# A change to a kernel

A Trainium2 kernel in raw Bass. Each change is traced through the code before it is run; then its result is given, and at the end why.

## The inputs

From the reference program:

~~~python
kernel_name = 'mk_recurrent_d1_jaxref_r8_6560c7'
~~~

The reference program's inputs, by name, type and shape:

~~~text
L0_attn_x: float32 [8, 512, 128]
L0_attn_Wq: float32 [8, 128, 128]
L0_attn_bq: float32 [8, 128]
L0_attn_Wk: float32 [8, 128, 128]
L0_attn_bk: float32 [8, 128]
L0_attn_Wv: float32 [8, 128, 128]
L0_attn_bv: float32 [8, 128]
L0_attn_Wo: float32 [8, 128, 128]
L0_attn_bo: float32 [8, 128]
L0_attn_g1: float32 [8, 128]
L0_attn_be1: float32 [8, 128]
L0_attn_g2: float32 [8, 128]
L0_attn_be2: float32 [8, 128]
L0_attn_W1: float32 [8, 128, 512]
L0_attn_c1: float32 [8, 512]
L0_attn_W2: float32 [8, 512, 128]
L0_attn_c2: float32 [8, 128]
L0_attn_gf: float32 [128]
L0_attn_bef: float32 [128]
L0_ffn_ln_g: float32 [128]
L0_ffn_ln_b: float32 [128]
L0_ffn_bn_g: float32 [128]
L0_ffn_bn_b: float32 [128]
L0_ffn_bn_mean: float32 [128]
L0_ffn_bn_var: float32 [128]
L0_ffn_Wr: float32 [128, 8]
L0_ffn_br: float32 [8]
L0_ffn_W_down: float32 [8, 128, 64]
L0_ffn_b_down: float32 [8, 64]
L0_ffn_W_up: float32 [8, 64, 128]
L0_ffn_b_up: float32 [8, 128]
~~~

## The kernel

This version passes the check below. Parts that the changes do not touch are left out, as marked.

~~~python
import concourse.bass as bass
from concourse import mybir
from contextlib import ExitStack
P = 128
EPS = 1e-5
DEN_EPS = 1e-6
def build(nc, x, Wq, bq, Wk, bk, Wv, bv, Wo, bo, g1, be1, g2, be2, W1, c1, W2, c2, gf, bef,
          ln_g, ln_b, bn_g, bn_b, bn_mean, bn_var, Wr, br, W_down, b_down, W_up, b_up, out):
    F32 = mybir.dt.float32
    F32R = mybir.dt.float32r
    I32 = mybir.dt.int32
    ALU = mybir.AluOpType
    ACT = mybir.ActivationFunctionType
    AX = mybir.AxisListType
    SEQS, S, D = x.shape
    L = Wq.shape[0]
    F = W1.shape[2]
    FC = F // P
    DH = D // 16
    UNITS = L * SEQS
    TT = S // P
# ... lines 22 to 26 left out
    with ExitStack() as ctx:
        def sb(name, shape, dt=F32):
            return ctx.enter_context(nc.sbuf_tensor(name, shape, dt))
        def ps(name, shape):
            return ctx.enter_context(nc.psum_tensor(name, shape, F32))
# ... lines 32 to 43 left out
        z_fm = sb("z_fm", [P, 2, S])
# ... lines 45 to 51 left out
        raw_att = sb("raw_att", [P, 3, D])
        raw_wo = sb("raw_wo", [P, D])
        raw_w1 = sb("raw_w1", [P, F])
        raw_w2 = sb("raw_w2", [P, FC, D])
        raw_g = sb("raw_g", [P, 2, D])
        bias_bc = sb("bias_bc", [P, 3 * D + F])
# ... lines 58 to 66 left out
        w_qk = sb("w_qk", [P, 2 * D])
# ... lines 68 to 71 left out
        w2_use = sb("w2_use", [P, FC, D])
# ... lines 73 to 77 left out
        k_e = sb("k_e", [P, TT, D])
        k_phi = sb("k_phi", [P, TT, D])
        q_e = sb("q_e", [P, TT, D])
        q_elu = sb("q_elu", [P, TT, D])
        q_ks = sb("q_ks", [P, TT, D])
        g_sb = sb("g_sb", [P, P])
        blk = sb("blk", [P, P])
        kvo = sb("kvo", [P, P])
        den = sb("den", [P, HT])
        den_e = sb("den_e", [P, HT])
        rden = sb("rden", [P, HT])
        q_nt = sb("q_nt", [P, TT, D])
        q_n = sb("q_n", [P, S])
        res_att = sb("res_att", [P, 2, TT, D])
        res_ffn = sb("res_ffn", [P, 2, TT, D])
        h1 = sb("h1", [P, TT, D])
        h2 = sb("h2", [P, 2, TT, D])
        z1_tm = sb("z1_tm", [P, TT, D])
        z1_hi = sb("z1_hi", [P, S], F32R)
        z1_lo = sb("z1_lo", [P, S], F32R)
        hid = sb("hid", [P, FC, S])
        st = sb("st", [P, 3 * TT, 6])
        mv = sb("mv", [P, 3 * TT, 2])
        ln_v = sb("ln_v", [P, 3 * TT])
# ... lines 102 to 109 stand in the diff
        down_ps = ps("down_ps", [P, TT, D])
# ... lines 111 to 124 stand in the diff
            fin_in last_c fin_c fin_n out_sent""".split()
        s = {n: sem(n) for n in names}
        fin_gated, y_ready, expert_in = ([sem(f"{n}{w}") for w in range(SEQS)]
                                         for n in ("fin_gated", "y_ready", "expert_in"))
        LOADS_A, LOADS_B = 8 * 16, 8 * 16
# ... lines 130 to 140 stand in the diff
        def load_b(sp, l):
            sp.dma_start(raw_wo[:, :], Wo[l]).then_inc(s["raw_b"], 16)
            sp.dma_start(raw_w2[:, :, :], W2[l].rearrange("(j p) n -> p j n", p=P)).then_inc(s["raw_b"], 16)
            sp.dma_start(raw_g[:, 1, :], row(g1, l, P)).then_inc(s["raw_b"], 16)
            sp.dma_start(raw_rows[:, R_BO, :], row(bo, l, P)).then_inc(s["raw_b"], 16)
            sp.dma_start(raw_rows[:, R_BE1, :], row(be1, l, P)).then_inc(s["raw_b"], 16)
            sp.dma_start(raw_rows[:, R_C2, :], row(c2, l, P)).then_inc(s["raw_b"], 16)
            sp.dma_start(raw_g[:, 0, :], row(g2, l - 1, P)).then_inc(s["raw_b"], 16)
            sp.dma_start(raw_rows[:, R_BE2P, :], row(be2, l - 1, P)).then_inc(s["raw_b"], 16)
        def dve_affines(dve, l):
            if not isinstance(l, int) or l > 0:
                dve.wait_ge(s["xa_ps"], l)
                dve.wait_ge(s["xf_ps"], l)
            nc.vector.tensor_scalar(lv[:, :], layer_vecs[:, l, :], 1.0, None, ALU.mult).then_inc(s["aff_s"], 1)
            dve.wait_ge(s["aff_s"], l * 3 + 1)
            nc.vector.tensor_scalar(aff_att[:, :], centre[:, :], lv[:, V_G2P:V_G2P + 1], lv[:, V_BE2P:V_BE2P + 1],
                                    ALU.mult, ALU.add).then_inc(s["aff_s"], 1)
            nc.vector.tensor_scalar(aff_ffn[:, :], centre[:, :], lv[:, V_G1:V_G1 + 1], lv[:, V_BE1:V_BE1 + 1],
                                    ALU.mult, ALU.add).then_inc(s["aff_s"], 1)
        def pe_fold_att(pe, l):
            pe.wait_ge(s["raw_a"], l * LOADS_A)
            pe.wait_ge(s["aff_s"], l * 3 + 3)
            nc.tensor.matmul(t_ps[:, 0:3 * D], aff_att[:, :], raw_att[:, :, :].rearrange("p a d -> p (a d)"),
                             start=True, stop=True).then_inc(s["xa_ps"], 1)
        def pe_fold_w1(pe, l):
            nc.tensor.matmul(t_ps[:, :], aff_ffn[:, :], raw_w1[:, :], start=True, stop=True).then_inc(s["xf_ps"], 1)
        def dve_fold_att(dve, l):
            dve.wait_ge(s["xa_ps"], l + 1)
            dve.wait_ge(s["wv_ready"], l)
            nc.vector.scalar_tensor_tensor(fold_att[:, :], bias_bc[:, 0:3 * D], 1.0 / D, t_ps[:, 0:3 * D],
                                           ALU.mult, ALU.add).then_inc(s["fold_a"], 1)
        def dve_fold_w1(dve, l):
            dve.wait_ge(s["xf_ps"], l + 1)
            dve.wait_ge(s["w1_split"], l * 2)
            nc.vector.scalar_tensor_tensor(fold_w1[:, :], bias_bc[:, 3 * D:3 * D + F], 1.0 / D, t_ps[:, :],
                                           ALU.mult, ALU.add).then_inc(s["fold_f"], 1)
        def act_w1_hi(act, l):
            act.wait_ge(s["fold_f"], l)
            act.wait_ge(s["up"], l * SEQS * FC)
# ... lines 180 to 184 left out
        def pe_fold_att_first(pe):
            pe.wait_ge(s["const_ready"], CONSTS_EARLY)
            pe.wait_ge(s["raw_a0"], 3 * 16)
            nc.tensor.matmul(up_ps[1][:, 0:3 * D], centre[:, :], raw_att[:, :, :].rearrange("p a d -> p (a d)"),
                             start=True, stop=False)
            pe.wait_ge(s["raw_b0"], 3 * 16)
            nc.tensor.matmul(up_ps[1][:, 0:3 * D], mean_f32[0:1, :], b_row[0:1, 0:3 * D],
                             start=False, stop=True).then_inc(s["xa_ps"], 1)
        def dve_fold_att_first(dve):
            dve.wait_ge(s["xa_ps"], 1)
            nc.vector.tensor_copy(w_qk[:, :], up_ps[1][:, 0:2 * D]).then_inc(s["qk_ready"], 1)
            nc.vector.tensor_copy(w_v[:, :], up_ps[1][:, 2 * D:3 * D]).then_inc(s["wv_ready"], 1)
        def pe_fold_w1_first(pe):
            pe.wait_ge(s["raw_w0"], 2 * 16)
            pe.wait_ge(s["aff_s"], 3)
            nc.tensor.matmul(up_ps[0][:, :], aff_ffn[:, :], raw_w1[:, :], start=True, stop=False)
            nc.tensor.matmul(up_ps[0][:, :], mean_f32[0:1, :], b_row[0:1, 3 * D:3 * D + F],
                             start=False, stop=True).then_inc(s["xf_ps"], 1)
        def dve_split_w1_first(dve):
            dve.wait_ge(s["xf_ps"], 1)
            nc.vector.tensor_copy(w1_hi[:, :], up_ps[0][:, :]).then_inc(s["w1_split"], 1)
            dve.wait_ge(s["w1_split"], 1)
            nc.vector.tensor_tensor(w1_lo[:, :], up_ps[0][:, :], w1_hi[:, :].bitcast(F32),
                                    ALU.subtract).then_inc(s["w1_split"], 1)
        def pool_rows(pool, l):
            if isinstance(l, int) and l == 0:
                pool.wait_ge(s["raw_r0"], 4 * 16)
            else:
                pool.wait_ge(s["raw_b"], l * LOADS_B)
            nc.gpsimd.tensor_tensor(row_sum[:, 0, :], raw_rows[:, R_BE2P, :], raw_rows[:, R_BO, :], ALU.add).then_inc(s["row_s"], 1)
            nc.gpsimd.tensor_tensor(row_sum[:, 1, :], raw_rows[:, R_BE1, :], raw_rows[:, R_C2, :], ALU.add).then_inc(s["row_s"], 1)
# ... lines 216 to 223 stand in the diff
            pool.wait_ge(s["kv_ps_s"], l * SEQS)
            pool.sem_inc(s["pool_waited"], 1)
            nc.gpsimd.tensor_copy(w_v[:, :], fold_att[:, 2 * D:3 * D]).then_inc(s["wv_ready"], 1)
        def pool_wo(pool, l):
            pool.wait_ge(s["kvo_ps_s"], l * SEQS)
            pool.sem_inc(s["pool_waited"], 1)
            nc.gpsimd.tensor_copy(w_o[:, :], raw_wo[:, :]).then_inc(s["wo_ready"], 1)
        def pool_att_rows(pool, l):
            pool.wait_ge(s["t2m"], l * SEQS)
            pool.sem_inc(s["pool_waited"], 1)
            nc.gpsimd.tensor_copy(g_att[:, :], raw_g[:, 0, :]).then_inc(s["gatt_ready"], 1)
            nc.gpsimd.tensor_tensor(att_row[:, :], row_sum[:, 0, :], raw_g[:, 0, :], ALU.subtract).then_inc(s["gatt_ready"], 1)
        def pool_ffn_rows(pool, l, in_use):
            if in_use:
                pool.wait_ge(s["t1m"], l * SEQS)
            pool.sem_inc(s["pool_waited"], 1)
            nc.gpsimd.tensor_copy(g_ffn[:, :], raw_g[:, 1, :]).then_inc(s["gffn_ready"], 1)
            nc.gpsimd.tensor_tensor(ffn_row[:, :], row_sum[:, 1, :], raw_g[:, 1, :], ALU.subtract).then_inc(s["gffn_ready"], 1)
        def pool_w2(pool, l, in_use):
            if in_use:
                pool.wait_ge(s["down"], l * SEQS)
# ... lines 245 to 279 left out
        group_of = {b: g for g, (b0, b1) in enumerate(STATS_GROUPS) for b in range(b0, b1)}
# ... lines 281 to 291 left out
        def act_rstd_x(act, g):
# ... lines 293 to 296 left out
            nc.scalar.activation(r_x[:, i0:i1], ln_x[:, i0:i1], ACT.Exp, scale=-0.5).then_inc(s["r_x_ready"], 1)
# ... lines 298 to 309 left out
        def act_xz(act, b):
            act.wait_ge(s["shift_x_s"], group_of[b] + 1)
            for t in range(TT):
                i = b * TT + t
                nc.scalar.activation(z_tm[:, b, t, :], x_tm[:, b, t, :], ACT.Identity, scale=r_x[:, i:i + 1],
# ... lines 315 to 320 left out
        def act_rstd_xn(act):
# ... lines 322 to 324 left out
            nc.scalar.activation(r_xn[:, :], ln_x[:, :], ACT.Exp, scale=-0.5).then_inc(s["r_xn_ready"], 1)
# ... lines 326 to 351 left out
        def pe_zf_transpose(pe, b):
            pe.wait_ge(s["zf"], zf_job(b) * TT + TT)
            for t in range(TT):
                last = nc.tensor.transpose(t_ps[:, t * P:(t + 1) * P], zf_tm[:, t, :], ident[:, :])
            last.then_inc(s["zf_ps"], 1)
        def act_zf_fm(act, b):
# ... lines 358 to 362 left out
            nc.scalar.activation(to, t_ps[:, :], ACT.Identity, scale=ffn_cols[:, C_LN_G:C_LN_G + 1],
# ... lines 364 to 367 left out
        def pe_ffn_cols(pe):
            pe.wait_ge(s["ffn_vec_in"], 6 * 16)
            nc.tensor.transpose(t_ps[:, 0:6], ffn_rows[0:6, :], ident[0:6, 0:6]).then_inc(s["ffn_cols_ps"], 1)
        def dve_cols(dve):
            dve.wait_ge(s["cols_ps"], 1)
            for i, (v, first, scale) in enumerate(((V_G1, 0, 1.0), (V_BE1, 0, 1.0 / D), (V_G2P, 1, 1.0), (V_BE2P, 1, 1.0 / D))):
                nc.vector.tensor_scalar(layer_vecs[:, first:first + L, v:v + 1],
                                        down_flat[:, i * L:(i + 1) * L].rearrange("p (v l) -> p l v", l=L), scale, None,
# ... lines 376 to 379 left out
        def dve_ffn_cols(dve):
            dve.wait_ge(s["ffn_cols_ps"], 1)
            nc.vector.tensor_copy(ffn_cols[:, 0:6], t_ps[:, 0:6]).then_inc(s["ffn_cols_ready"], 1)
        def act_bn_rstd(act):
# ... lines 384 to 386 left out
            nc.scalar.activation(bn_v[:, 1:2], bn_v[:, 0:1], ACT.Exp, scale=-0.5).then_inc(s["bn_rstd"], 1)
# ... lines 388 to 398 left out
        def pe_logits(pe):
            pe.wait_ge(s["bn_chain"], 3)
            pe.wait_ge(s["row_in"], 32)
            nc.tensor.matmul(t_ps[0:SEQS, 0:E], z_bn[:, :], wr_sb[:, :], start=True, stop=True).then_inc(s["logit_ps"], 1)
# ... lines 403 to 406 left out
        def pe_gate_bc(pe):
            pe.wait_ge(s["gate_diag"], 1)
            nc.tensor.matmul(t_ps[:, 0:SEQS], ones[0:SEQS, :], gate_d[:, :], start=True, stop=True).then_inc(s["gate_ps"], 1)
        def dve_logits(dve):
            lgs = s["logit"]
            dve.wait_ge(s["logit_ps"], 1)
            nc.vector.tensor_tensor(lg[:, :], t_ps[0:SEQS, 0:E], br_bc[:, :], ALU.add).then_inc(lgs, 1)
# ... lines 414 to 417 left out
        def dve_route(dve):
            lgs = s["logit"]
            dve.wait_ge(s["softmax_e"], 1)
            nc.vector.reciprocal(r_cols[:, 3:4], r_cols[:, 1:2]).then_inc(lgs, 1)
            dve.wait_ge(lgs, 4)
            nc.vector.tensor_scalar(lg_e[:, :], lg_e[:, :], r_cols[:, 3:4], None, ALU.mult).then_inc(lgs, 1)
            dve.wait_ge(lgs, 5)
            nc.vector.reduce_max(r_cols[:, 4:5], lg_e[:, :], AX.X).then_inc(lgs, 1)
            dve.wait_ge(lgs, 6)
            nc.vector.tensor_scalar(gate_d[:, :], ident[0:SEQS, 0:SEQS], r_cols[:, 4:5], None, ALU.mult).then_inc(s["gate_diag"], 1)
            nc.vector.tensor_scalar(lg[:, :], lg_e[:, :], r_cols[:, 4:5], None, ALU.is_equal).then_inc(lgs, 1)
            dve.wait_ge(lgs, 7)
            nc.vector.tensor_tensor(lg[:, :], lg[:, :], expert_m8[:, :], ALU.mult).then_inc(lgs, 1)
            dve.wait_ge(lgs, 8)
            nc.vector.tensor_reduce(r_cols[:, 5:6], lg[:, :], AX.X, ALU.min).then_inc(lgs, 1)
            dve.wait_ge(lgs, 9)
            nc.vector.tensor_scalar(expert_i[:, :], r_cols[:, 5:6], float(E), None, ALU.add).then_inc(s["routed"], 1)
        def dve_gate_bc(dve):
            dve.wait_ge(s["gate_ps"], 1)
            nc.vector.tensor_copy(gate_bc[:, :], t_ps[:, 0:SEQS]).then_inc(s["gate_bc_ready"], 1)
            nc.vector.tensor_scalar(half_gate[:, :], t_ps[:, 0:SEQS], 0.5, None, ALU.mult).then_inc(s["gate_bc_ready"], 1)
# ... lines 439 to 453 stand in the diff
            elif i == 2:
                pe.wait_ge(s["e_hid_s"], 2)
            elif i == 3:
                pe.wait_ge(s["gate_a"], 2)
            else:
                pe.wait_ge(s["e_hid_s"], i - 1)
            nc.tensor.matmul(e_down_bank[i][0:HID, :], ew_down[:, w, :], zf_fm[:, w, :], start=True, stop=True).then_inc(s["e_down"], 1)
        def act_expert_relu(act, i):
            w = EXPERTS[i]
            act.wait_ge(s["e_down"], i + 1)
            if i >= 2:
                act.wait_ge(s["e_up"], i - 1)
            nc.scalar.activation(e_hid[0:HID, i % 2, :], e_down_bank[i][0:HID, :], ACT.Relu,
                                 bias=eb_down[:, w:w + 1]).then_inc(s["e_hid_s"], 1)
        def pe_expert_up(pe, i):
            w = EXPERTS[i]
            pe.wait_ge(s["e_hid_s"], i + 1)
            if i == 0:
                pe.wait_ge(s["const_ready"], CONSTS)
                pe.wait_ge(s["h1_s"], UNITS)
            elif i == 2:
                pe.wait_ge(s["z1lo_s"], UNITS)
            elif i == 3:
                pe.wait_ge(s["gelu"], (UNITS - 1) * FC + 3)
            elif i == 4:
                pe.wait_ge(s["gelu"], (UNITS - 1) * FC + 2)
            elif i == 5:
                pe.wait_ge(s["gelu"], UNITS * FC)
# ... lines 482 to 485 left out
            for t in range(TT):
                last = nc.tensor.matmul(e_up_bank[i][:, t, :], e_hid[:, i % 2, t * P:(t + 1) * P], ew_up[:, w, :],
                                        start=True, stop=True)
            last.then_inc(s["e_up"], 1)
        def act_expert_tanh(act, i):
# ... lines 491 to 494 left out
            nc.scalar.activation(gate_tm[:, w, :, :], e_up_bank[i], ACT.Tanh,
                                 scale=half_gate[:, w:w + 1]).then_inc(s["gate_t"], 1)
        def dve_expert_gate(dve, i):
            w = EXPERTS[i]
            dve.wait_ge(s["gate_t"], i + 1)
            nc.vector.scalar_tensor_tensor(gate_tm[:, w, :, :], gate_tm[:, w, :, :], 1.0, e_up_bank[i],
                                           ALU.add, ALU.mult).then_inc(s["gate_a"], 1)
        def act_expert_silu(act, i):
            w = EXPERTS[i]
            act.wait_ge(s["e_up"], i + 1)
            nc.scalar.activation(gate_tm[:, w, :, :], e_up_bank[i], ACT.Silu,
                                 scale=gate_bc[:, w:w + 1]).then_inc(s["gated"], 1)
        def is_unit(u):
            return not isinstance(u, int) or 0 <= u < UNITS
        def is_final(u):
            return isinstance(u, int) and UNITS - SEQS <= u < UNITS
        def after_first(u):
            return not isinstance(u, int) or u > 0
        def is_layer(l):
            return not isinstance(l, int) or l < L
        def cols8(ln1, ln2, fin):
            used = [i for i, on in enumerate((ln1, ln2, fin)) if on]
            return slice(used[0] * TT, used[-1] * TT + TT)
        def tile(flat, t):
            return flat[:, t * P:(t + 1) * P]
        def z_ready(engine, u):
            if isinstance(u, int) and u < SEQS:
                engine.wait_ge(s["xz"], TT * (u + 1))
            else:
                engine.wait_ge(s["z2n"], TT * (u - SEQS + 1))
        def pe_state_transpose(pe, u, b):
            z_ready(pe, u)
# ... lines 527 to 547 stand in the diff
                pe.wait_ge(s["kvo_sb"], u)
            for t in range(TT):
                last = nc.tensor.matmul(G_PS, z_tm[:, b, t, :], k_phi[:, t, :], start=(t == 0), stop=(t == TT - 1))
            last.then_inc(s["g_ps_s"], 1)
        def pe_kv_ksum(pe, u):
            pe.wait_ge(s["g_sb_s"], u + 1)
            if after_first(u):
                pe.wait_ge(s["q_ks_s"], u)
            nc.tensor.matmul(KV_PS[:, 0, :], w_v[:, :], g_sb[:, :], start=True, stop=True)
            nc.tensor.matmul(KV_PS[:, 1, :], mean_f32[:, :], g_sb[:, :], start=True, stop=True).then_inc(s["kv_ps_s"], 1)
        def pe_kvo(pe, u):
            pe.wait_ge(s["blk_s"], u + 1)
            nc.tensor.matmul(KVO_PS, blk[:, :], w_o[:, :], start=True, stop=True).then_inc(s["kvo_ps_s"], 1)
        def pe_qn_transpose(pe, u):
            pe.wait_ge(s["qn"], u + 1)
            if is_unit(u - 2):
                pe.wait_ge(s["gelu"], (u - 2) * FC + 2)
            for t in range(TT):
                last = nc.tensor.transpose(tile(up_ps[1], t), q_nt[:, t, :], ident[:, :])
            last.then_inc(s["qn_ps"], 1)
        def pe_att(pe, u):
            pe.wait_ge(s["qn_fm"], u + 1)
            pe.wait_ge(s["kvo_sb"], u + 1)
            if after_first(u):
                pe.wait_ge(s["h1_s"], u)
            for t in range(TT):
                last = nc.tensor.matmul(att_ps[:, t, :], tile(q_n, t), kvo[:, :], start=True, stop=True)
            last.then_inc(s["att_done"], 1)
        def pe_z1_transpose(pe, u, state_copies):
            pe.wait_ge(s["z1n"], TT * (u + 1))
            pe.wait_ge(s["zfm"], state_copies)
# ... lines 579 to 585 stand in the diff
                if after_first(u):
                    pe.wait_ge(s["gelu"], u * FC)
            for j in chunks:
                if j == 1:
# ... lines 590 to 595 stand in the diff
                nc.tensor.matmul(up_bank[j], w_hi, z1_hi[:, :], start=True, stop=False)
                nc.tensor.matmul(up_bank[j], w_lo, z1_hi[:, :], start=False, stop=False)
                nc.tensor.matmul(up_bank[j], w_hi, z1_lo[:, :], start=False, stop=True).then_inc(s["up"], 1)
        def pe_down(pe, u, tiles):
            pe.wait_ge(s["gelu"], u * FC + FC)
            if after_first(u):
                pe.wait_ge(s["h2_s"], u)
            for t in tiles:
                for j in range(FC):
                    last = nc.tensor.matmul(down_ps[:, t, :], hid[:, j, t * P:(t + 1) * P], w2_use[:, j, :],
                                            start=(j == 0), stop=(j == FC - 1))
            if tiles[-1] == TT - 1:
                last.then_inc(s["down"], 1)
        def stages(l, b):
            p = l * SEQS + b
            return p, is_unit(p), is_unit(p - 1), is_unit(p - 2), is_unit(p - 3), is_unit(p + 1), is_unit(p + 2)
        ZF_TILES = {2: (0, 1), 6: (2, 3)}
        def in_layers(l, first, last):
            return first <= l <= last if isinstance(l, int) else True
        def pe_bank_job(pe, l, b, p):
            if isinstance(l, int) and l == 0 and b == 2:
                pe.wait_ge(s["zfm"], p + 2)
                pe_ffn_cols(pe)
                return s["ffn_cols_ready"], 1
            if isinstance(l, int) and l == 0 and b in (6, 7):
                w = 0 if b == 6 else SEQS - 1
                pe.wait_ge(s["zfm"], p + 2)
                pe_zf_transpose(pe, w)
                return s["zf_fm_s"], zf_job(w) + 1
            if in_layers(l, 1, L - 2) and b == SEQS - 1:
                pe.wait_ge(s["zfm"], p + 2)
                pe_zf_transpose(pe, l)
                return s["zf_fm_s"], zf_job(l) + 1
            if in_layers(l, 0, L - 2) and b == 4:
                pe.wait_ge(s["zfm"], p + 2)
                pe_fold_att(pe, l + 1)
                return s["fold_a"], l + 1
            if in_layers(l, 0, L - 2) and b == 5:
                pe.wait_ge(s["zfm"], p + 2)
                pe_fold_w1(pe, l + 1)
                return s["fold_f"], l + 1
            if isinstance(l, int) and l == L - 1 and b in (1, 3):
                pe.wait_ge(s["zfm"], p + 2)
                if b == 1:
                    pe_logits(pe)
                    return s["logit"], 1
                pe_gate_bc(pe)
                return s["gate_bc_ready"], 2
            return None
        def pe_period(pe, l, b, between=None):
            p, att, ln1, ffn, ln2, proj, state = stages(l, b)
            keys = p + 1 if att else UNITS
            if ffn:
                if b == 2:
                    pe.wait_ge(s["w1_split"], l * 2 + 2)
                pe_up(pe, p - 2, keys, (0,))
            if att:
                pe_kz(pe, p, b)
            if ffn:
                pe_up(pe, p - 2, keys, (1, 2, 3))
            if att:
                if b == 0:
                    pe.wait_ge(s["wv_ready"], l + 1)
                pe_kv_ksum(pe, p)
            read = pe_bank_job(pe, l, b, p)
# ... lines 661 to 668 stand in the diff
                if b == 2:
                    pe.wait_ge(s["w2_ready"], l + 1)
                pe_down(pe, p - 2, (0, 1))
            if att:
                if b == 0:
                    pe.wait_ge(s["wo_ready"], l + 1)
                pe_kvo(pe, p)
            if ffn:
                pe_down(pe, p - 2, (2,))
            if ln1:
                if read:
                    pe.wait_ge(*read)
                pe_z1_transpose(pe, p - 1, p + 2 if state or not isinstance(p, int) else UNITS)
            if att:
                pe_qn_transpose(pe, p)
            if ffn:
                pe_down(pe, p - 2, (3,))
            if att:
                pe_att(pe, p)
            if state:
                if ln1:
                    pe.wait_ge(s["z1lo_s"], p)
                pe_state_transpose(pe, p + 2, (b + 2) % SEQS)
        def act_gelu(act, u, chunks):
            if after_first(u):
                act.wait_ge(s["down"], u)
            for j in chunks:
                act.wait_ge(s["up"], u * FC + j + 1)
                nc.scalar.activation(hid[:, j, :], up_bank[j], ACT.Gelu).then_inc(s["gelu"], 1)
        def act_rstd(act, p, ln1, ln2, fin):
            c = cols8(ln1, ln2, fin)
            if ln1:
                act.wait_ge(s["mv1_s"], TT * p)
            if ln2:
                act.wait_ge(s["mv2_s"], TT * (p - 2))
            if fin:
                act.wait_ge(s["mv3_s"], TT * (p - 3 - UNITS + SEQS))
            if after_first(p - 1):
                act.wait_ge(s["rstd_s"], p - 1)
                if is_unit(p - 2):
                    act.wait_ge(s["shift_s"], p - 1)
            nc.scalar.activation(ln_v[:, c], mv[:, c, 1], ACT.Ln, bias=eps_col[:, :]).then_inc(s["lnv_s"], 1)
            act.wait_ge(s["lnv_s"], p)
            if is_unit(p - 4):
                act.wait_ge(s["z2n"], TT * (p - 3))
            if isinstance(p, int) and is_final(p - 5):
# ... lines 715 to 731 stand in the diff
            act.wait_ge(s["qn_ps"], u + 1)
            if after_first(u):
                act.wait_ge(s["att_done"], u)
            nc.scalar.activation(q_n[:, :], up_ps[1][:, :], ACT.Identity).then_inc(s["qn_fm"], 1)
        def act_z1_hi(act, u):
            act.wait_ge(s["t1_ps"], u + 1)
            if after_first(u):
                act.wait_ge(s["up"], u * FC)
                act.wait_ge(s["z1lo_s"], u)
            nc.scalar.activation(z1_hi[:, :], t_ps[:, :], ACT.Identity).then_inc(s["z1hi_s"], 1)
        def act_norm2(act, p, b):
            act.wait_ge(s["shift_s"], p)
            for t in range(TT):
                i = TT + t
                nc.scalar.activation(z_tm[:, b, t, :], h2[:, b % 2, t, :], ACT.Identity, scale=rstd[:, i:i + 1],
                                     bias=shift[:, i:i + 1]).then_inc(s["z2n"], 1)
# ... lines 748 to 755 stand in the diff
            fin = isinstance(p, int) and is_final(p - 4)
            if ffn:
                act_gelu(act, p - 2, range(FC))
                if b == 1 and in_layers(l, 1, L - 1):
                    act_w1_hi(act, l)
                nc.scalar.preload_act_table_set("natural_log_exp_and_others")
            if ln1 or ln2 or fin:
                act_rstd(act, p, ln1, ln2, fin)
            if proj:
                act_k_exp(act, p + 1)
            if in_layers(l, 1, L - 2) and b == SEQS - 1 and is_unit(p):
                act_zf_fm(act, l)
            if behind_keys:
                behind_keys()
            if proj:
                act_q_exp(act, p + 1)
            if ln1:
                act_z1_hi(act, p - 1)
            if att:
                act_qn_copy(act, p)
            if is_unit(p - 1):
# ... lines 777 to 783 left out
        def dve_h1(dve, u, half):
            dve.wait_ge(s["att_done"], u + 1)
            dve.wait_ge(s["t2m"], u + 1)
            if after_first(u):
                dve.wait_ge(s["z1n"], TT * u)
            nc.vector.tensor_tensor(h1[:, :, :], att_ps[:, :, :], res_att[:, half, :, :], ALU.add).then_inc(s["h1_s"], 1)
        def dve_h2(dve, u, b):
            dve.wait_ge(s["down"], u + 1)
            dve.wait_ge(s["t1m"], u + 1)
            if after_first(u) and after_first(u - 1):
# ... lines 794 to 804 left out
        def dve_shift(dve, p, ln1, ln2, fin):
# ... lines 806 to 809 left out
            if is_unit(p - 4):
                dve.wait_ge(s["z2n"], TT * (p - 3))
            nc.vector.tensor_scalar(shift[:, c], m_r[:, c], -1.0, 1.0, ALU.mult, ALU.add).then_inc(s["shift_s"], 1)
        def dve_norm1(dve, p, u):
            dve.wait_ge(s["shift_s"], p)
            if after_first(u):
# ... lines 816 to 820 left out
        def dve_z1_lo(dve, u):
            dve.wait_ge(s["z1hi_s"], u + 1)
            nc.vector.tensor_tensor(z1_lo[:, :], t_ps[:, :], z1_hi[:, :].bitcast(F32), ALU.subtract).then_inc(s["z1lo_s"], 1)
        def pool_res_att(pool, u, b):
            z_ready(pool, u)
            if after_first(u) and after_first(u - 1):
# ... lines 827 to 832 left out
        def pool_res_ffn(pool, u, b):
            if after_first(u) and after_first(u - 1):
# ... lines 835 to 841 left out
        def pool_period(pool, l, b):
            p = l * SEQS + b
            in_use = not isinstance(l, int) or l > 0
            if b == 0 and is_unit(p):
# ... lines 846 to 848 left out
            if is_unit(p):
                pool_res_att(pool, p, b)
            if b == 0 and is_unit(p) and in_use:
# ... lines 852 to 854 left out
            if b == 2 and is_unit(p):
# ... lines 856 to 858 left out
            if is_unit(p - 2):
                pool_res_ffn(pool, p - 2, (b - 2) % SEQS)
            if b == 0 and is_unit(p) and in_use:
                pool_wo(pool, l)
            if b == 2 and is_unit(p) and in_use:
# ... lines 864 to 869 left out
        def dve_blocks(dve, u):
            dve.wait_ge(s["kv_ps_s"], u + 1)
            if after_first(u):
# ... lines 873 to 877 left out
        def dve_q_ks(dve, u):
            dve.wait_ge(s["kv_ps_s"], u + 1)
            dve.wait_ge(s["q_elu_s"], u + 1)
            if after_first(u):
                dve.wait_ge(s["den_s"], u)
            nc.vector.scalar_tensor_tensor(q_ks[:, :, :], q_elu[:, :, :], 1.0, KV_PS[:, 1:2, :].to_broadcast([P, TT, D]),
                                           ALU.add, ALU.mult).then_inc(s["q_ks_s"], 1)
        def dve_den(dve, u):
            dve.wait_ge(s["q_ks_s"], u + 1)
            if after_first(u):
                dve.wait_ge(s["den_e_s"], u)
            nc.vector.tensor_reduce(den[:, :], q_ks[:, :, :].rearrange("p t (h d) -> p (t h) d", d=DH), AX.X,
                                    ALU.add).then_inc(s["den_s"], 1)
        def dve_rden(dve, u):
            dve.wait_ge(s["den_s"], u + 1)
            if after_first(u):
                dve.wait_ge(s["rden_s"], u)
            nc.vector.tensor_scalar(den_e[:, :], den[:, :], DEN_EPS, None, ALU.add).then_inc(s["den_e_s"], 1)
            dve.wait_ge(s["den_e_s"], u + 1)
            if after_first(u):
                dve.wait_ge(s["qn"], u)
            nc.vector.reciprocal(rden[:, :], den_e[:, :]).then_inc(s["rden_s"], 1)
        def dve_q_n(dve, u):
            dve.wait_ge(s["rden_s"], u + 1)
            if after_first(u):
                dve.wait_ge(s["qn_ps"], u)
            heads = "p t (h d) -> p (t h) d"
            nc.vector.scalar_tensor_tensor(q_nt[:, :, :].rearrange(heads, d=DH), q_elu[:, :, :].rearrange(heads, d=DH), 1.0,
                                           rden[:, :].unsqueeze(2).to_broadcast([P, HT, DH]),
                                           ALU.add, ALU.mult).then_inc(s["qn"], 1)
        def dve_k_floor(dve, u):
            dve.wait_ge(s["kexp"], u + 1)
# ... lines 910 to 924 stand in the diff
            dve.wait_ge(s["rstd_s"], p)
            if w == 0:
                dve.wait_ge(s["fin_in"], 4 * 16)
            else:
                dve.wait_ge(s["z2n"], TT * (FIRST_LAST + w))
            for t in range(TT):
                nc.vector.scalar_tensor_tensor(last_t[:, t, :], h2[:, w % 2, t, :], mv[:, TT + t, 0:1], fin_bc[:, 0, :],
                                               ALU.subtract, ALU.mult).then_inc(s["last_c"], 1)
            dve.wait_ge(s["last_c"], TT * (w + 1))
            for t in range(TT):
                nc.vector.scalar_tensor_tensor(z_tm[:, w, t, :], last_t[:, t, :], rstd[:, TT + t:TT + t + 1], fin_bc[:, 1, :],
                                               ALU.mult, ALU.add).then_inc(s["z2n"], 1)
        def dve_final_affine(dve, p, w):
            dve.wait_ge(s["rstd_s"], p)
            if w > 0:
                dve.wait_ge(s["fin_n"], TT * w)
            for t in range(TT):
                nc.vector.scalar_tensor_tensor(fin_t[:, t, :], z_tm[:, w, t, :], mv[:, 2 * TT + t, 0:1], fin_bc[:, 2, :],
                                               ALU.subtract, ALU.mult).then_inc(s["fin_c"], 1)
            dve.wait_ge(s["fin_c"], TT * (w + 1))
            for t in range(TT):
# ... lines 946 to 963 left out
        def dve_period(dve, l, b, early=None, between=None, gap=None):
# ... lines 965 to 997 left out
            last = isinstance(p, int) and is_final(p - 3)
            if ln1 or (ln2 and not last):
                dve_shift(dve, p, ln1, ln2 and not last, False)
# ... lines 1001 to 1009 left out
            if proj:
                dve_k_phi(dve, p + 1)
            if last:
                dve_last_affine(dve, p, p - 3 - FIRST_LAST)
            if ffn:
                dve_h2(dve, p - 2, b)
            if b == 1 and in_layers(l, 1, L - 1):
                dve_w1_lo(dve, l)
            if in_layers(l, 1, L - 2) and b in ZF_TILES and is_unit(p):
                dve_zf(dve, l, ZF_TILES[b])
            if proj:
                dve_q_elu(dve, p + 1)
            if fin:
                dve_final_affine(dve, p, w)
            if ffn:
                dve_stats_of(dve, h2[:, b % 2], TT, s["h2_s"], p - 1, "st2_s")
            if b == 3 and is_layer(l + 1):
                dve_affines(dve, l + 1)
        with nc.Block() as block:
            @block.sync
            def _(sp):
                def load_x(b0, b1):
# ... lines 1032 to 1038 stand in the diff
                sp.dma_start(raw_rows[:, R_C2, :], row(c2, 0, P)).then_inc(s["raw_r0"], 16)
                for i, v in enumerate((g1, be1, g2, be2)):
                    sp.dma_start(vec_rows[i * L:(i + 1) * L, :], v).then_inc(s["vec_in"], 16)
                sp.dma_start(b_row[:, 3 * D:3 * D + F], c1[0:1, :]).then_inc(s["raw_w0"], 16)
                load_x(2, 4)
                load_x(4, 6)
                sp.dma_start(raw_w2[:, :, :], W2[0].rearrange("(j p) n -> p j n", p=P)).then_inc(s["raw_w20"], 16)
                load_x(6, 8)
                for i, v in enumerate((ln_g, ln_b, bn_g, bn_b, bn_mean, bn_var)):
                    sp.dma_start(ffn_rows[i:i + 1, :], v.rearrange("(a n) -> a n", a=1)).then_inc(s["ffn_vec_in"], 16)
                sp.wait_ge(s["xa_ps"], 1)
                sp.wait_ge(s["xf_ps"], 1)
                load_a(sp, 1)
                sp.wait_ge(s["wo_ready"], 1)
                sp.wait_ge(s["w2_ready"], 1)
                load_b(sp, 1)
                sp.dma_start(wr_sb[:, :], Wr).then_inc(s["row_in"], 16)
                sp.dma_start(br_bc[:, :], br.rearrange("(a n) -> a n", a=1).to_broadcast([SEQS, E])).then_inc(s["row_in"], 16)
                for i, v in enumerate((g2, be2)):
                    sp.dma_start(fin_bc[:, i, :], row(v, L - 1, P)).then_inc(s["fin_in"], 16)
                for i, v in enumerate((gf, bef)):
                    sp.dma_start(fin_bc[:, 2 + i, :], v.rearrange("(a n) -> a n", a=1).to_broadcast([P, D])).then_inc(s["fin_in"], 16)
# ... lines 1061 to 1129 left out
            def _(pe):
# ... lines 1131 to 1140 left out
                        pe_period(pe, l, b)
                for b in range(SEQS):
                    pe_period(pe, L - 1, b)
                last = UNITS - 1
                pe_up(pe, last - 1, UNITS, range(FC))
                pe_expert_down(pe, 0)
                pe_expert_down(pe, 1)
                pe_down(pe, last - 1, (0, 1))
                pe_expert_up(pe, 0)
                pe_down(pe, last - 1, (2,))
                pe_z1_transpose(pe, last, UNITS)
                pe_expert_up(pe, 1)
                pe_down(pe, last - 1, (3,))
                pe_up(pe, last, UNITS, range(FC))
                pe_down(pe, last, range(TT))
                pe_expert_down(pe, 2)
                pe_expert_down(pe, 3)
                for i in range(2, SEQS):
                    pe_expert_up(pe, i)
                    if i + 2 < SEQS:
                        pe_expert_down(pe, i + 2)
# ... lines 1162 to 1168 stand in the diff
                act.dma_start(raw_g[:, 1, :], row(g1, 0, P)).then_inc(s["raw_r0"], 16)
                act.wait_ge(s["const_ready"], CONSTS_EARLY)
                act_rstd_x(act, 0)
                act_rstd_x(act, 1)
                act_state_copy(act, 0, 0)
                act_period(act, -1, SEQS - 1, None, lambda: act_rstd_x(act, 2))
                act_period(act, 0, 0, lambda: act_rstd_x(act, 3), lambda: act_xz(act, 2))
                act_period(act, 0, 1, None, lambda: act_xz(act, 3))
                def second(b, then):
                    act_xz(act, b)
                    then(act)
                act_period(act, 0, 2, None, lambda: second(4, lambda a: act_rstd_x(a, 4)))
                act_period(act, 0, 3, None, lambda: second(5, act_bn_rstd))
                act_period(act, 0, 4, None, lambda: second(6, act_rstd_xn))
                act_period(act, 0, 5, None, lambda: act_xz(act, 7))
                act_period(act, 0, 6, None, lambda: act_zf_fm(act, 0))
                act_period(act, 0, 7, None, lambda: act_zf_fm(act, SEQS - 1))
                with act.Fori(1, L - 1) as l:
                    for b in range(SEQS):
                        act_period(act, l, b)
                act_period(act, L - 1, 0)
# ... lines 1190 to 1193 left out
                p = UNITS
                act_gelu(act, p - 2, range(FC))
# ... lines 1196 to 1203 left out
                act_gelu(act, p - 1, range(FC))
# ... lines 1205 to 1221 left out
            def _(dve):
# ... lines 1223 to 1262 left out
                p, last = UNITS, UNITS - 1
                dve_h1(dve, last, last % 2)
# ... lines 1265 to 1270 left out
                dve_norm1(dve, p, last)
                dve_last_affine(dve, p, 5)
                dve_z1_lo(dve, last)
# ... lines 1274 to 1299 left out
NAMES = ("x", "Wq", "bq", "Wk", "bk", "Wv", "bv", "Wo", "bo", "g1", "be1", "g2", "be2", "W1", "c1", "W2", "c2",
# ... lines 1301 to 1317 left out
~~~

## The check

Each version is built for the chip and then run in the instruction-level simulator with its race detector on. The run must end, and the outputs must be finite and agree with the reference within bounds. A version can fail by a data race, a semaphore race, a deadlock, NaN or inf, wrong values, a read of memory that it has not written, or a refusal by the build. The simulator fills memory that was never written with NaN and refuses most reads of bytes that still belong to an earlier tile.

## Change 1, to the kernel above

~~~diff
--- before.py
+++ after.py
@@ -102,8 +102,8 @@
         rstd = sb("rstd", [P, 3 * TT])
         m_r = sb("m_r", [P, 3 * TT])
         shift = sb("shift", [P, 3 * TT])
-        q_ps = ps("q_ps", [P, TT, D])
-        k_ps = ps("k_ps", [P, TT, D])
+        kq_ps = ps("kq_ps", [P, TT, 2, D])
+        k_ps, q_ps = kq_ps[:, :, 0, :], kq_ps[:, :, 1, :]
         small_ps = ps("small_ps", [P, 4, P])
         G_PS, KV_PS, KVO_PS = small_ps[:, 0, :], small_ps[:, 1:3, :], small_ps[:, 3, :]
         up_ps = [ps(f"up_ps{i}", [P, S]) for i in range(2)]
@@ -111,14 +111,14 @@
         att_ps = ps("att_ps", [P, TT, D])
         t_ps = ps("t_ps", [P, S])
         down_flat = down_ps[:, :, :].rearrange("p t d -> p (t d)")
-        q_flat = q_ps[:, :, :].rearrange("p t d -> p (t d)")
+        kq_bank = tuple(kq_ps[:, 2 * i:2 * i + 2, :, :].rearrange("p t w d -> p (t w d)") for i in range(2))
         names = """const_ready raw_a0 raw_b0 raw_w0 raw_r0 raw_wo0 raw_w20 vec_in ffn_vec_in row_in cols_ps cols_ready lv_ready ffn_cols_ps ffn_cols_ready
             bn_stats stats ln_x_s r_x_ready r_x_sq v_xn_ready r_xn_ready r_f_ready mr_x_s shift_x_s
             xz ln_xn_s zf zf_ps zf_fm_s bn_ln bn_rstd bn_chain logit_ps logit softmax_e gate_diag
             gate_ps gate_bc_ready routed e_down e_hid_s e_up gate_t gate_a gated
             raw_a raw_b aff_s xa_ps xf_ps fold_a fold_f w1_split dve_waited pool_waited
             row_s qk_ready wv_ready wo_ready gatt_ready gffn_ready w2_ready
-            t2_ps zfm kproj krel kexp tk kphi qproj qrel qexp q_elu_s
+            t2_ps zfm kqproj krel kexp tk kphi qrel qexp q_elu_s
             g_ps_s g_sb_s kv_ps_s blk_s kvo_ps_s kvo_sb q_ks_s den_s den_e_s rden_s qn qn_ps qn_fm
             t2a t2m t1a t1m att_done h1_s st1_s mv1_s h2_s st2_s mv2_s st3_s mv3_s lnv_s rstd_s mr_s shift_s
             z1n t1_ps z1hi_s z1lo_s up gelu down z2n
@@ -130,11 +130,11 @@
         def row(v, l, n):
             return v[slice(l, l + 1) if isinstance(l, int) else bass.ds(l, 1), :].to_broadcast([n, v.shape[1]])
         def load_a(sp, l):
-            sp.dma_start(raw_att[:, 0, :], Wq[l]).then_inc(s["raw_a"], 16)
-            sp.dma_start(raw_att[:, 1, :], Wk[l]).then_inc(s["raw_a"], 16)
+            sp.dma_start(raw_att[:, 0, :], Wk[l]).then_inc(s["raw_a"], 16)
+            sp.dma_start(raw_att[:, 1, :], Wq[l]).then_inc(s["raw_a"], 16)
             sp.dma_start(raw_att[:, 2, :], Wv[l]).then_inc(s["raw_a"], 16)
-            sp.dma_start(bias_bc[:, 0:D], row(bq, l, P)).then_inc(s["raw_a"], 16)
-            sp.dma_start(bias_bc[:, D:2 * D], row(bk, l, P)).then_inc(s["raw_a"], 16)
+            sp.dma_start(bias_bc[:, 0:D], row(bk, l, P)).then_inc(s["raw_a"], 16)
+            sp.dma_start(bias_bc[:, D:2 * D], row(bq, l, P)).then_inc(s["raw_a"], 16)
             sp.dma_start(bias_bc[:, 2 * D:3 * D], row(bv, l, P)).then_inc(s["raw_a"], 16)
             sp.dma_start(bias_bc[:, 3 * D:3 * D + F], row(c1, l, P)).then_inc(s["raw_a"], 16)
             sp.dma_start(raw_w1[:, :], W1[l]).then_inc(s["raw_a"], 16)
@@ -216,8 +216,7 @@
             pool.wait_ge(s["row_s"], l * 2 + 2)
         def pool_qk(pool, l):
             pool.wait_ge(s["fold_a"], l)
-            pool.wait_ge(s["qproj"], l * SEQS)
-            pool.wait_ge(s["kproj"], l * SEQS)
+            pool.wait_ge(s["kqproj"], l * SEQS)
             pool.sem_inc(s["pool_waited"], 1)
             nc.gpsimd.tensor_copy(w_qk[:, :], fold_att[:, 0:2 * D]).then_inc(s["qk_ready"], 1)
         def pool_wv(pool, l):
@@ -439,15 +438,16 @@
         EXPERTS = tuple(reversed(range(SEQS)))
         TANH = 2
         small_flat = small_ps[:, :, :].rearrange("p a b -> p (a b)")
-        e_down_bank = (q_flat, small_flat, small_flat, q_flat, small_flat, q_flat, small_flat, q_flat)
+        e_down_bank = (kq_bank[0], small_flat, small_flat, kq_bank[0], small_flat, kq_bank[0], small_flat, kq_bank[0])
         def by_tile(bank):
             return bank.rearrange("p (t d) -> p t d", d=D)
-        e_up_bank = (att_ps[:, :, :], q_ps[:, :, :], by_tile(t_ps[:, :]), k_ps[:, :, :], by_tile(up_ps[1][:, :]),
+        e_up_bank = (att_ps[:, :, :], by_tile(kq_bank[0]), by_tile(t_ps[:, :]), by_tile(kq_bank[1]), by_tile(up_ps[1][:, :]),
                      by_tile(up_ps[0][:, :]), att_ps[:, :, :], by_tile(t_ps[:, :]))
         def pe_expert_down(pe, i):
             w = EXPERTS[i]
             pe.wait_ge(expert_in[w], 64)
             if i == 0:
+                pe.wait_ge(s["kphi"], UNITS)
                 pe.wait_ge(s["q_elu_s"], UNITS)
             elif i == 1:
                 pe.wait_ge(s["kvo_sb"], UNITS)
@@ -527,21 +527,17 @@
             for t in range(TT):
                 last = nc.tensor.transpose(t_ps[:, t * P:(t + 1) * P], z_tm[:, b, t, :], ident[:, :])
             last.then_inc(s["t2_ps"], 1)
-        def pe_k(pe, u, b):
+        def pe_kq(pe, u, b):
             pe.wait_ge(s["zfm"], u + 1)
             if after_first(u):
                 pe.wait_ge(s["kphi"], u)
-            if is_unit(u - 3):
-                pe.wait_ge(s["gelu"], (u - 3) * FC + 3)
-            for t in range(TT):
-                last = nc.tensor.matmul(k_ps[:, t, :], z_fm[:, b % 2, t * P:(t + 1) * P], w_qk[:, D:2 * D], start=True, stop=True)
-            last.then_inc(s["kproj"], 1)
-        def pe_q(pe, u, b):
-            if after_first(u):
                 pe.wait_ge(s["q_elu_s"], u)
             for t in range(TT):
-                last = nc.tensor.matmul(q_ps[:, t, :], z_fm[:, b % 2, t * P:(t + 1) * P], w_qk[:, 0:D], start=True, stop=True)
-            last.then_inc(s["qproj"], 1)
+                if t == 2 and is_unit(u - 3):
+                    pe.wait_ge(s["gelu"], (u - 3) * FC + 3)
+                last = nc.tensor.matmul(kq_ps[:, t, :, :].rearrange("p w d -> p (w d)"), z_fm[:, b % 2, t * P:(t + 1) * P],
+                                        w_qk[:, :], start=True, stop=True)
+            last.then_inc(s["kqproj"], 1)
         def pe_kz(pe, u, b):
             pe.wait_ge(s["kphi"], u + 1)
             if after_first(u):
@@ -579,7 +575,7 @@
             for t in range(TT):
                 last = nc.tensor.transpose(t_ps[:, t * P:(t + 1) * P], z1_tm[:, t, :], ident[:, :])
             last.then_inc(s["t1_ps"], 1)
-        up_bank = (up_ps[0][:, :], up_ps[1][:, :], k_ps[:, :, :].rearrange("p t d -> p (t d)"), up_ps[0][:, :])
+        up_bank = (up_ps[0][:, :], up_ps[1][:, :], kq_bank[1], up_ps[0][:, :])
         def pe_up(pe, u, keys, chunks):
             if chunks[0] == 0:
                 pe.wait_ge(s["z1lo_s"], u + 1)
@@ -590,6 +586,7 @@
                     pe.wait_ge(s["qn_fm"], min(u + 2, UNITS) if isinstance(u, int) else u + 2)
                 if j == 2:
                     pe.wait_ge(s["kphi"], keys)
+                    pe.wait_ge(s["q_elu_s"], keys)
                 if j == 3:
                     pe.wait_ge(s["gelu"], u * FC + 1)
                 w_hi, w_lo = w1_hi[:, j * P:(j + 1) * P], w1_lo[:, j * P:(j + 1) * P]
@@ -661,8 +658,7 @@
             if proj:
                 if b == SEQS - 1:
                     pe.wait_ge(s["qk_ready"], l + 2)
-                pe_k(pe, p + 1, b + 1)
-                pe_q(pe, p + 1, b + 1)
+                pe_kq(pe, p + 1, b + 1)
             if between:
                 between()
             if ffn:
@@ -715,17 +711,17 @@
                 act.wait_ge(s["fin_n"], TT * (p - 4 - UNITS + SEQS))
             nc.scalar.activation(rstd[:, c], ln_v[:, c], ACT.Exp, scale=-0.5).then_inc(s["rstd_s"], 1)
         def act_k_exp(act, u):
-            act.wait_ge(s["kproj"], u + 1)
+            act.wait_ge(s["kqproj"], u + 1)
             if after_first(u):
                 act.wait_ge(s["kphi"], u)
-            nc.scalar.activation(k_e[:, :, :], k_ps[:, :, :], ACT.Relu, scale=-1.0).then_inc(s["krel"], 1)
+            nc.scalar.activation(k_e[:, :, :], k_ps, ACT.Relu, scale=-1.0).then_inc(s["krel"], 1)
             act.wait_ge(s["krel"], u + 1)
             nc.scalar.activation(k_e[:, :, :], k_e[:, :, :], ACT.Exp, scale=-1.0).then_inc(s["kexp"], 1)
         def act_q_exp(act, u):
-            act.wait_ge(s["qproj"], u + 1)
+            act.wait_ge(s["kqproj"], u + 1)
             if after_first(u):
                 act.wait_ge(s["q_elu_s"], u)
-            nc.scalar.activation(q_e[:, :, :], q_ps[:, :, :], ACT.Relu, scale=-1.0).then_inc(s["qrel"], 1)
+            nc.scalar.activation(q_e[:, :, :], q_ps, ACT.Relu, scale=-1.0).then_inc(s["qrel"], 1)
             act.wait_ge(s["qrel"], u + 1)
             nc.scalar.activation(q_e[:, :, :], q_e[:, :, :], ACT.Exp, scale=-1.0).then_inc(s["qexp"], 1)
         def act_qn_copy(act, u):
@@ -748,8 +744,7 @@
         def act_state_copy(act, u, b):
             act.wait_ge(s["t2_ps"], u + 1)
             if after_first(u) and after_first(u - 1):
-                act.wait_ge(s["qproj"], u - 1)
-                act.wait_ge(s["kproj"], u - 1)
+                act.wait_ge(s["kqproj"], u - 1)
             nc.scalar.activation(z_fm[:, b % 2, :], t_ps[:, :], ACT.Identity).then_inc(s["zfm"], 1)
         def act_period(act, l, b, between=None, behind_keys=None):
             p, att, ln1, ffn, ln2, proj, state = stages(l, b)
@@ -910,15 +905,16 @@
             nc.vector.tensor_scalar(k_e[:, :, :], k_e[:, :, :], -1.0, 1.0, ALU.add, ALU.add).then_inc(s["tk"], 1)
         def dve_k_phi(dve, u):
             dve.wait_ge(s["tk"], u + 1)
+            dve.wait_ge(s["qrel"], u + 1)
             if after_first(u):
                 dve.wait_ge(s["g_ps_s"], u)
-            nc.vector.scalar_tensor_tensor(k_phi[:, :, :], k_ps[:, :, :], 1.0, k_e[:, :, :],
+            nc.vector.scalar_tensor_tensor(k_phi[:, :, :], k_ps, 1.0, k_e[:, :, :],
                                            ALU.add, ALU.max).then_inc(s["kphi"], 1)
         def dve_q_elu(dve, u):
             dve.wait_ge(s["qexp"], u + 1)
             if after_first(u):
                 dve.wait_ge(s["qn"], u)
-            nc.vector.scalar_tensor_tensor(q_elu[:, :, :], q_e[:, :, :], -1.0, q_ps[:, :, :],
+            nc.vector.scalar_tensor_tensor(q_elu[:, :, :], q_e[:, :, :], -1.0, q_ps,
                                            ALU.add, ALU.max).then_inc(s["q_elu_s"], 1)
         FIRST_LAST = UNITS - SEQS
         def dve_last_affine(dve, p, w):
@@ -1032,7 +1028,7 @@
                     sp.dma_start(x_tm[:, b0:b1, :, :], x_dram[:, b0:b1]).then_inc(x_in[b0], 16)
                 load_x(0, 1)
                 load_x(1, 2)
-                for i, v in enumerate((bq, bk, bv)):
+                for i, v in enumerate((bk, bq, bv)):
                     sp.dma_start(b_row[:, i * D:(i + 1) * D], v[0:1, :]).then_inc(s["raw_b0"], 16)
                 sp.dma_start(raw_rows[:, R_BO, :], row(bo, 0, P)).then_inc(s["raw_r0"], 16)
                 sp.dma_start(raw_rows[:, R_BE1, :], row(be1, 0, P)).then_inc(s["raw_r0"], 16)
@@ -1162,7 +1158,7 @@
             @block.scalar
             def _(act):
                 for i, v in enumerate((Wk, Wq, Wv)):
-                    act.dma_start(raw_att[:, (1, 0, 2)[i], :], v[0]).then_inc(s["raw_a0"], 16)
+                    act.dma_start(raw_att[:, i, :], v[0]).then_inc(s["raw_a0"], 16)
                 nc.scalar.preload_act_table_set("natural_log_exp_and_others")
                 act.dma_start(raw_wo[:, :], Wo[0]).then_inc(s["raw_wo0"], 16)
                 act.dma_start(raw_w1[:, :], W1[0]).then_inc(s["raw_w0"], 16)
~~~

### Trace

1. Hunks in order.
- `q_ps`, `k_ps` become strided views of `kq_ps` [P, TT, 2, D].
- `q_flat` gives way to `kq_bank[0..1]`; `kproj`, `qproj` merge into `kqproj`.
- `load_a`: Wk/bk in slot 0, Wq/bq in slot 1.
- `pool_qk`: one wait on `kqproj`.
- `e_down_bank`, `e_up_bank` move to `kq_bank`; `pe_expert_down(0)` gains `kphi`.
- `pe_k`, `pe_q` merge into `pe_kq`; the `gelu` wait moves to t == 2.
- `up_bank[2]` is `kq_bank[1]`; `pe_up` j == 2 gains `q_elu_s`.
- `pe_period` calls `pe_kq`.
- `act_k_exp`, `act_q_exp`, `act_state_copy` wait on `kqproj`.
- `dve_k_phi` gains `qrel`; DVE reads the views.
- First-layer loads: `b_row` order, `raw_att` slot i.

2. Shapes. `t_ps[:, :]` of [P, S] takes a matmul of free size F, and `up_bank` has four chunks, so S = F = 512, TT = FC = 4, D = 128, SEQS = 8. `kq_ps` is 4·2·128·4 = 4096 B per partition, two banks; tile t sits at t·1024 B. Call bank A tiles 0, 1 and bank B tiles 2, 3. Banks: 2 + small 1 + up 2 + down 1 + att 1 + t 1 = 8, each tensor a multiple of 2 KiB. Each `pe_kq` output is 256 fp32 inside one bank. The Trainium skill, PSUM — Partial Sum Buffer, says `first_mm` clears bits, not data; tile 1's `start=True` leaves tile 0's values readable, and every matmul is a single group. Both views now span banks A and B, and that page forbids two engines in one bank at once, reads included. Views are [128, 4, 128] with step 256 elements, one PSUM input per DVE instruction.

3. Column order. `w_qk` = fold columns 0:2D = (K, Q) from `raw_att` slots 0, 1; `kq_ps[..,0,:]` is K. Layer 0: `(Wk, Wq, Wv)` into slot i, `b_row` from `(bk, bq, bv)`. Later layers: `bias_bc[:, 0:D]` = bk. The four loads agree with the views.

4. `kqproj` counts one per unit, as both old names did: value u+1 after unit u. The increment on the last matmul covers all four, since the Trainium skill, TensorE: Matmul & The Clock Gate, states that matmuls complete in program order. `pool_qk` at l·8 and `act_state_copy` at u−1 keep their meaning. The call of the first projection (lines 1131 to 1140) is left out.

5. Readers of unit u against each other. ACT K-relu then ACT Q-relu; DVE `k_phi` waits `tk` (after `kexp`, after `krel`) and `qrel ≥ u+1`; DVE `q_elu` waits `qexp ≥ u+1`. Both DVE reads follow both ACT reads. ACT's reads of u+1 wait `kqproj ≥ u+2`, whose matmuls waited `kphi ≥ u+1` and `q_elu_s ≥ u+1`. No ACT and DVE read can overlap.

6. `pe_kq(u)` against `up_bank[2]` (bank B). In period p, u = p+1: `pe_up(p−2, j=2)` writes B, Gelu reads it and brings `gelu` to (p−2)·4+3. `pe_kq` waits (u−3)·4+3, the same number, before t = 2. For p = 5: unit 3, wait 15. Tiles 0, 1 write only bank A, whose readers of unit p are covered by `kphi ≥ u`, `q_elu_s ≥ u`. For u = 0, 1, 2 no FFN unit has written B. `pe_up` j = 2 waits `kphi`, `q_elu_s ≥ keys` = p+1, all reads of unit p. Gelu j = 2 follows that matmul through `up`, so it is apart from DVE's reads too.

7. Can `dve_k_phi`'s new `qrel ≥ p+2` (period p) close a cycle? ACT reaches `act_q_exp(p+1)` after Gelu, `act_w1_hi` (b = 1, from layer 1 on), `act_rstd`, `act_k_exp`, `act_zf_fm`, `behind_keys`. It waits `q_elu_s ≥ p+1`, from DVE period p−1. `act_rstd` needs statistics that `dve_shift(p)` already consumes before `dve_k_phi`. `act_zf_fm(l)` at b = 7 follows `pe_zf_transpose`, which waits `zf` from `dve_zf` at b = 2 and b = 6, earlier periods. In periods (0,6) and (0,7), `behind_keys` is `act_zf_fm`, after `pe_bank_job`, which PE issues before `pe_kq`, so it precedes `kqproj` anyway. `act_xz` waits `shift_x_s`, and `act_rstd_x`, `act_bn_rstd`, `act_rstd_xn` wait on DVE results; the DVE calls that raise these (lines 965 to 997, 1223 to 1262) are left out. `dve_period` takes `early`, `between`, `gap`; the printed part from `dve_k_phi` to the end calls none of them, so in-period hooks come before `dve_k_phi`. On printed lines no ACT step ahead of the Q-relu needs DVE work at or after `dve_k_phi` of the same period.

8. Can `pe_up`'s new `q_elu_s ≥ p+1` cycle? `dve_q_elu(p)` runs in DVE period p−1, after `dve_h2(p−3)` (PE `down`, period p−1), and waits `qexp` (ACT p−1) and `qn ≥ p` (`dve_q_n(p−1)`). All come from PE work of period p−1, which precedes period p on PE. `pe_kq`'s `q_elu_s ≥ p+1` is the same value. In the tail `keys` = UNITS, reached by `dve_q_elu(UNITS−1)` in period UNITS−2. `dve_k_phi` delays `kphi`, needed by `pe_kz` only in the next period.

9. Expert tail, bank A. `e_down(0)` writes A after `kphi`, `q_elu_s ≥ UNITS`, past every view read. Relu 0 reads A (`e_hid_s` 1). `e_up(1)` writes A after `e_hid_s ≥ 2`. Tanh 1 and DVE gate 1 read it; `e_down(3)` waits `gate_a ≥ 2`. `e_down(5)` waits `e_hid_s ≥ 4`, relu 3; `e_down(7)` waits 6, relu 5. A plays the old `q_flat` role with each write behind its reader.

10. Bank B in the tail. `pe_up(last−1)` j = 2 follows Gelu of unit last−2 chunk 2? `pe_kq`'s Gelu wait is absent in period `last` (no `proj`). `pe_up` at chunk 0 waits `gelu ≥ u·4`, all chunks of unit u−1, so yes. `e_up(3)` writes B after `gelu ≥ (UNITS−1)·4+3`, Gelu of the last unit's chunk 2. `by_tile(kq_bank[1])` is [128, 4, 128] contiguous, 512 fp32. While ACT Gelu reads B, `e_down(0)` writes A, a different bank.

11. `dve_k_phi` writes `k_phi` after `g_ps_s ≥ u`; `k_e` is rewritten by ACT only after `kphi ≥ u`. `q_e` after `q_elu_s ≥ u`. These waits are kept and still name the right readers.

12. Weighing. Layout, biases and counts agree; every shared-bank pair has a wait. The riskiest new access is DVE's read of `k_ps` in banks that ACT's Q-relu also reads, closed by `dve.wait_ge(s["qrel"], u + 1)`; next is `pe_up` j = 2 over Q values in bank B, closed by `q_elu_s ≥ keys`. The remaining exposure is a cycle through that `qrel` wait in the layer-0 hooks, which the printed lines do not form. The version is expected to pass.

Verdict before the run: it passes the check (chance of passing: 77 in 100).

### Result

The version passed the check. It also gave the right result on a Trainium2 chip.

## Why change 1 passed

A near version failed with a data race:

~~~text
PsumBankConflict: PSUM bank conflict (core 0): DVE READ(kq_ps) and the earlier Activation READ(kq_ps) both use PSUM bank 0, partitions 0-31, and nothing orders them: the earlier instruction is Activation instruction #16 and engine DVE is only synchronized with Activation instructions through #13.
Prior Instruction I-3138 : ACT Activation wait:S[kqproj]>=1 out=[dt.float32@q_e_set:[[512, 128], [1, 512]]] in=[dt.float32@kq_ps_set+128:[[1024, 128], [256, 4], [1, 128]], 0, -1, 0] func=ActivationFunctionType.Relu  update:S[qrel]++1
[cut]
~~~

From that version to this one:

~~~diff
--- before.py
+++ after.py
@@ -906,4 +906,5 @@
         def dve_k_phi(dve, u):
             dve.wait_ge(s["tk"], u + 1)
+            dve.wait_ge(s["qrel"], u + 1)
             if after_first(u):
                 dve.wait_ge(s["g_ps_s"], u)
~~~

The change packs K and Q into `kq_ps` [P, TT, 2, D]: 4·2·128·4 = 4096 B per partition, two banks. `k_ps` and `q_ps` interleave with step 256 elements, so each touches both banks. The deciding rule is in the Trainium skill, PSUM — Partial Sum Buffer: two engines must not use one bank and quadrant at once, even two reads of disjoint columns. The message agrees.

The weakest place is `dve_k_phi`, which reads `k_ps`. Its wait on `tk` reaches ScalarE only through `kexp`, the end of `act_k_exp`. The Relu in `act_q_exp` comes later and reads `q_ps`. Before the change `q_ps` and `k_ps` were separate one-bank tensors, which kept the two reads apart. Now `dve.wait_ge(s["qrel"], u + 1)` puts the DVE read behind that Relu.

The near version lacks only that line. Its message names I-3138, a Relu reading `kq_ps_set+128` with `[256, 4], [1, 128]` and updating `qrel`: the Q read. DVE was synchronized through Activation #13, likely the Exp that raises `kexp`, while the Relu is #16. The DVE instruction is cut off and is likely the read in `dve_k_phi`. The near version on a chip: not run.

The reverse order is closed by `pe_kq`, which waits on `kphi` and `q_elu_s` before ScalarE's next reads.

The trace in hindsight. Step 5 decided it, on step 2's finding that both views span both banks; step 12 named the `qrel` wait as the closing line, the one the near version lacks. One sentence of step 7 is too broad: in the closing periods the printed call `dve_shift(dve, p, ln1, ln2 and not last, False)` takes only the first-norm columns, so it does not consume the `mv2_s` and `mv3_s` statistics that `act_rstd` also waits for; the finished run shows no cycle there. Step 7 rested on left-out lines: the waits inside `act_rstd_x`, `act_bn_rstd`, `act_rstd_xn` and `dve_shift`, and the place of the `dve_period` hooks, were inferred. Step 4 left the first projection's call unseen. The finished run settles that the `qrel` wait forms no cycle in layer 0 and that the first projection is counted properly. The pattern `[[1024, 128], [256, 4], [1, 128]]` in the message confirms step 2's shapes: TT = 4, D = 128.

To carry over. When two PSUM tensors are merged into interleaved views of shared banks, list every ScalarE, VectorE and TensorE access per bank and check that each cross-engine pair has a wait, read against read included, even where the columns are disjoint.
